# A change to a kernel

A Trainium2 kernel in Tile. Each change is traced through the code before it is run; then its result is given, and at the end why.

## The inputs

From the reference program:

~~~python
kernel_name = 'mk_adaln_ffn_d1_seqx_r2_9d275b'
~~~

The reference program's inputs, by name, type and shape:

~~~text
x: float32 [16, 512, 512]
fside_16xSxS_0: float32 [16, 512, 512]
cond_64: float32 [16, 64]
mask_BxS_bk0: bool [16, 512]
L0_cond_g_in: float32 [512]
L0_cond_null_attn_bias: float32 [16]
L0_cond_Wq: float32 [512, 1024]
L0_cond_Wkv: float32 [512, 128]
L0_cond_Wo: float32 [1024, 512]
L0_cond_g_out: float32 [512]
L0_ffn_norm_weight: float32 [512]
L0_ffn_router_weight: float32 [16, 512]
L0_ffn_router_bias: float32 [16]
L0_ffn_fc1_weight: float32 [16, 2048, 512]
L0_ffn_fc1_bias: float32 [16, 2048]
L0_ffn_fc2_weight: float32 [16, 512, 2048]
L0_ffn_fc2_bias: float32 [16, 512]
~~~

## The kernel

This version passes the check below. Parts that the changes do not touch are left out, as marked.

~~~python
from contextlib import ExitStack
import concourse.bass as bass
import concourse.tile as tile
from concourse import mybir
from concourse.masks import make_identity
from concourse._compat import with_exitstack
F32 = mybir.dt.float32
BF16 = mybir.dt.bfloat16
F16 = mybir.dt.float16
I32 = mybir.dt.int32
U8 = mybir.dt.uint8
AF = mybir.ActivationFunctionType
ALU = mybir.AluOpType
AX = mybir.AxisListType
PSUM = bass.MemoryType.PSUM
DRAM = bass.MemoryType.DRAM
P = 128
EPS = 1e-5
BIG = float(2.0**100)
@with_exitstack
def tile_adaln_ffn(
    ctx: ExitStack,
# ... lines 23 to 41 left out
):
    nc = tc.nc
    B, N, D = x.shape
    H = 2 * bias.shape[0]
    DH = null_kv.shape[1]
    E, _, F = fc1.shape
    NT = B * N
    TT = NT // P
    CAP = NT // E
    DC = D // P
    FC = F // P
    QB = N // P
    HP = H // 2
    NC = P // E
    CR = TT // NC
    G = CAP // P
# ... lines 58 to 61 left out
    SW = off[-1] + ext[-1]
    PB = 3 * (QB - 1) + QB
    toff = [sum(QB - k for k in range(kb)) for kb in range(QB)]
    TB = SW // P
    SQ = 32
    SN = P // SQ
    x_t = x.rearrange("b n d -> (b n) d")
    out_t = out.rearrange("b n d -> (b n) d")
    dram = ctx.enter_context(tc.tile_pool(name="dram", bufs=1, space=DRAM))
    table = dram.tile([NT, D], F32, name="table")
    gtab = dram.tile([NT, E], F32, name="gtab")
    ctab = dram.tile([E * TT, P], F32, name="ctab")
    causal = dram.tile([HP, P, 2, SW], F32, name="causal")
    keep = ctx.enter_context(tc.tile_pool(name="keep", bufs=1))
    ident = keep.tile([P, P], F32, name="ident")
    make_identity(nc, ident)
    lt = keep.tile([P, E, TT], F32, name="lt")
    ones = keep.tile([P, P], F32, name="ones")
    nc.vector.memset(ones, 1.0)
    same = keep.tile([P, P], F32, name="same")
# ... lines 82 to 90 left out
    ahead_of = keep.tile([P, P], F32, name="ahead_of")
# ... lines 92 to 95 left out
    same16 = keep.tile([P, P], F16, name="same16")
    nc.vector.tensor_copy(same16, same)
    ahead16 = keep.tile([P, P], F16, name="ahead16")
    nc.vector.tensor_copy(ahead16, ahead_of)
    bits = keep.tile([P, 31], I32, name="bits")
# ... lines 101 to 103 left out
        def __init__(self, engine):
            self.engine = engine
        def __getattr__(self, name):
            made = getattr(self.engine, name)
            return lambda *args, **kwargs: tc.keep_in_program_order(made(*args, **kwargs))
    te, ve, se, ge = [Pinned(a) for a in (nc.tensor, nc.vector, nc.scalar, nc.gpsimd)]
    with ExitStack() as st:
        const = st.enter_context(tc.tile_pool(name="const", bufs=1))
        work = st.enter_context(tc.tile_pool(name="work", bufs=2))
        xnp = st.enter_context(tc.tile_pool(name="xnp", bufs=QB))
        small = st.enter_context(tc.tile_pool(name="small", bufs=4))
        seq = st.enter_context(tc.tile_pool(name="seq", bufs=2))
        biasp = st.enter_context(tc.tile_pool(name="biasp", bufs=2))
        probs = st.enter_context(tc.tile_pool(name="probs", bufs=2))
        probd = st.enter_context(tc.tile_pool(name="probd", bufs=1))
        probt = st.enter_context(tc.tile_pool(name="probt", bufs=2))
        qap = st.enter_context(tc.tile_pool(name="qap", bufs=2))
        outp = st.enter_context(tc.tile_pool(name="outp", bufs=2 * HP - 2))
        ps_s = st.enter_context(tc.tile_pool(name="ps_s", bufs=4, space=PSUM))
        ps_t = st.enter_context(tc.tile_pool(name="ps_t", bufs=1, space=PSUM))
        ps_m = st.enter_context(tc.tile_pool(name="ps_m", bufs=3, space=PSUM))
        wkv_c = wkv.rearrange("(c p) n -> p c n", p=P)
        wvk_sb = const.tile([P, DC, 2 * DH], F32, name="wvk_sb")
        g_in_sb = const.tile([P, DC], F32, name="g_in_sb")
        wq_sb = const.tile([P, DC, H * DH], F32, name="wq_sb")
        nb_sb = const.tile([P, H], F32, name="nb_sb")
        nn_sb = const.tile([P, H], F32, name="nn_sb")
        vk_col = const.tile([P, 1], F32, name="vk_col")
        nv_col = const.tile([P, 1], F32, name="nv_col")
        wo_sb = const.tile([P, HP, D], F32, name="wo_sb")
        g_out_sb = const.tile([P, D], F32, name="g_out_sb")
        nw_sb = const.tile([P, D], F32, name="nw_sb")
        rw_sb = const.tile([P, DC, E], F32, name="rw_sb")
        rb_sb = const.tile([P, E], F32, name="rb_sb")
# ... lines 138 to 158 left out
        mhalf = const.tile([P, 1], F32, name="mhalf")
        nc.vector.memset(mhalf, -0.5)
        one_sb = const.tile([P, P], BF16, name="one_sb")
# ... lines 162 to 165 left out
        for i in range(2):
            km = const.tile([P, N], BF16, name=f"km{i}")
            nc.vector.memset(km, 0.0)
            kms.append(km)
        class Norm:
            def __init__(self, tag):
                self.tag = tag
            def column(self, name, n=1):
                return small.tile([P, n], F32, name=f"{self.tag}_{name}", tag=f"{self.tag}_{name}")
            def inv_sqrt(self, src, mul):
                t = self.column("t")
                ve.tensor_scalar(t, src, mul, EPS, ALU.mult, ALU.add)
                r = self.column("r")
                ge.tensor_tensor(r, t, mhalf, ALU.pow)
                return r
            def measure(self, src):
                self.src = src
                s6 = self.column("s6", nc.vector.BN_STATS_DIM)
                ve.bn_stats(s6, src)
                self.mv = self.column("mv", nc.vector.BN_AGGR_DIM)
                ve.bn_aggr(self.mv, s6)
                self.r = self.inv_sqrt(self.mv[:, 1:2], 1.0)
            def apply(self, dst):
                ve.tensor_scalar(dst, self.src, self.mv[:, 0:1], self.r, ALU.subtract, ALU.mult)
        def load_bias(p):
            bt = biasp.tile([P, 2, SW], F32, name=f"bias_{p}", tag="bias")
# ... lines 192 to 203 left out
        class Sequence:
            def __init__(self, b):
                self.b = b
                self.xts, self.xns, self.ots, self.xfs, self.zs, self.zps = {}, {}, [], {}, {}, {}
            def load(self, t):
                b = self.b
                rows = slice(b * N + t * P, b * N + (t + 1) * P)
                xt = work.tile([P, D], F32, name=f"x_{b}_{t}", tag="x")
                nc.sync.dma_start(out=xt, in_=x_t[rows, :])
                nc.sync.dma_start(out=out_t[rows, :], in_=xt)
                self.xts[t] = xt
            def turn(self, t):
                if t == 0:
                    self.xnt = seq.tile([P, DC, N], F32, name=f"xnt_{self.b}", tag="xnt")
                tp = ps_t.tile([P, DC, P], F32, name=f"xtp_{self.b}_{t}", tag="t")
                for c in range(DC):
                    te.transpose(tp[:, c, :], self.xns[t][:, c * P : (c + 1) * P], ident)
                ve.tensor_tensor(
                    self.xnt[:, :, t * P : (t + 1) * P], tp,
                    g_in_sb.unsqueeze(2).to_broadcast([P, DC, P]), ALU.mult,
                )
            def mask(self):
                m8 = small.tile([DH + 1, N], U8, name=f"m8_{self.b}", tag="m8", bufs=1)
                self.km = kms[self.b % 2]
                for r in (0, DH):
                    nc.sync.dma_start(out=m8[r : r + 1, :], in_=mask[self.b : self.b + 1, :])
                for r in (0, DH):
                    ve.tensor_scalar(
                        self.km[r : r + 1, :], m8[r : r + 1, :], BIG, -BIG, ALU.mult, ALU.add
                    )
            def keys_values(self, i):
                if i == 0:
                    self.ka = seq.tile([P, N], F32, name=f"ka_{self.b}", tag="ka")
                    self.vt = seq.tile([DH, N], F32, name=f"vt_{self.b}", tag="vt")
                toks = slice(i * N // 2, (i + 1) * N // 2)
                kp = ps_m.tile([P, N // 2], F32, name=f"kp_{self.b}_{i}", tag="m")
# ... lines 240 to 246 left out
            def turn_values(self):
                tp = ps_t.tile([P, QB, DH], F32, name=f"vtp_{self.b}", tag="t")
                for t in range(QB):
                    te.transpose(tp[:, t, :], self.vt[:, t * P : (t + 1) * P], ident[:DH, :DH])
                self.vp = seq.tile([P, QB, DH], F32, name=f"vp_{self.b}", tag="vp")
                se.copy(self.vp, tp)
            def project(self, t, i):
                b = self.b
                if i == 0:
                    self.zs[t] = work.tile([P, D], F32, name=f"z_{b}_{t}", tag="z")
                cols = slice(i * D // 2, (i + 1) * D // 2)
                op = ps_m.tile([P, D // 2], F32, name=f"op_{b}_{t}_{i}", tag="m")
# ... lines 259 to 266 left out
            def project_part(self, t, cs):
                b = self.b
                op = ps_m.tile([P, D], F32, name=f"opp_{b}_{t}_{cs[0]}", tag="m")
# ... lines 270 to 274 left out
                if cs[0] == 0:
                    self.zps[t] = xnp.tile([P, D], F32, name=f"zp_{b}_{t}", tag="xn")
# ... lines 277 to 280 left out
            def turn_router(self, t):
                b = self.b
                xf = self.xfs.pop(t)
                self.rp = ps_m.tile([P, DC, P], F32, name=f"xfp_{b}_{t}", tag="m")
                for c in range(DC):
                    te.transpose(self.rp[:, c, :], xf[:, c * P : (c + 1) * P], ident)
                self.xft = work.tile([P, DC, P], F32, name=f"xft_{b}_{t}", tag="xft")
                se.copy(self.xft, self.rp)
            def logits(self, t):
                lp = self.rp[:, 0, :E]
                for c in range(DC):
                    te.matmul(
                        lp, self.xft[:, c, :], rw_sb[:, c, :], start=(c == 0), stop=(c == DC - 1)
                    )
                ve.tensor_tensor(lt[:, :, self.b * QB + t], lp, rb_sb, ALU.add)
        class InNorm:
            def __init__(self, sq, t):
                self.sq, self.t, self.norm = sq, t, Norm("ln")
            def a(self):
                self.norm.measure(self.sq.xts.pop(self.t))
            def b(self):
                xn = xnp.tile([P, D], F32, name=f"xn_{self.sq.b}_{self.t}", tag="xn")
                self.norm.apply(xn)
                self.sq.xns[self.t] = xn
            def c(self):
                pass
            d = root = c
        class OutNorm:
            def __init__(self, sq, t):
                self.sq, self.t, self.norm = sq, t, Norm("lo")
            def a(self):
                self.z = self.sq.zs.pop(self.t)
                self.norm.measure(self.z)
            def b(self, tail=False):
                self.norm.apply(self.z)
                (ve if tail else ge).tensor_tensor(self.z, self.z, g_out_sb, ALU.mult)
            def c(self):
                sq, t = self.sq, self.t
                self.xf = work.tile([P, D], F32, name=f"xf_{sq.b}_{t}", tag="xf")
                self.ss = small.tile([P, 1], F32, name=f"ss_{sq.b}_{t}", tag="ss")
                se.activation(self.xf, self.z, AF.Square, accum_out=self.ss)
            def root(self):
                self.rr = Norm("rms").inv_sqrt(self.ss, 1.0 / D)
            def d(self):
                sq, t = self.sq, self.t
                ve.scalar_tensor_tensor(self.xf, self.z, self.rr, nw_sb, ALU.mult, ALU.mult)
                row = sq.b * N + t * P
                nc.sync.dma_start(out=table[row : row + P, :], in_=self.xf)
                sq.xfs[t] = self.xf
        class Pair:
            def __init__(self, sq, hp):
                self.sq, self.hp = sq, hp
                self.name = f"{sq.b}_{hp}"
                self.sps = {}
            def queries(self):
                qp = ps_m.tile([P, N], F32, name=f"qp_{self.name}", tag="m")
                for c in range(DC):
                    te.matmul(
                        qp, wq_sb[:, c, self.hp * P : (self.hp + 1) * P], self.sq.xnt[:, c, :],
                        start=(c == 0), stop=(c == DC - 1),
                    )
                    if c == DC // 2 - 1:
                        yield
                self.qa = qap.tile([P, N], F32, name=f"qa_{self.name}", tag="qa")
                se.activation(self.qa, qp, AF.Copy, scale=scale)
            def scores(self, *blocks):
                sq = self.sq
                sps = [
                    ps_s.tile([P, N], F32, name=f"sp_{self.name}_{j}_{blocks[0]}", tag="s")
# ... lines 350 to 367 left out
            def reduce(self, q, bias_t):
                if q == QB - 1:
                    self.pt = probs.tile([P, 2, PB, P], F32, name=f"p_{self.name}", tag="p")
                    self.nm = small.tile([P, 2, QB], F32, name=f"nm_{self.name}", tag="nm")
                    self.sm = small.tile([P, 2, QB], F32, name=f"sm_{self.name}", tag="sm")
                def blocks(a):
                    return a.rearrange("p (k c) -> p k c", c=P)
# ... lines 375 to 382 left out
            def row(self, j, q):
                return self.pt[:, j, q : q + 3 * q + 1 : 3, :]
            def exps(self, q):
                for j in range(2):
                    cols = self.row(j, q)
                    se.activation(
                        cols, cols, AF.Exp, bias=self.nm[:, j, q : q + 1], scale=-1.0,
                        accum_out=self.sm[:, j, q : q + 1],
                    )
            def sums(self):
                hp = self.hp
                ne = small.tile([P, 2, QB], F32, name=f"ne_{self.name}", tag="ne")
                ve.tensor_tensor(
                    ne, self.nm, nb_sb[:, 2 * hp : 2 * hp + 2].unsqueeze(2).to_broadcast([P, 2, QB]),
                    ALU.add,
                )
                se.activation(ne, ne, AF.Exp)
                ve.tensor_tensor(self.sm, self.sm, ne, ALU.add)
                self.rs = small.tile([P, 2, QB], F32, name=f"rs_{self.name}", tag="rs")
                ve.reciprocal(self.rs, self.sm)
            def normalize(self, *qs):
                for q in qs:
                    for j in range(2):
                        cols, r = self.row(j, q), self.rs[:, j, q : q + 1]
                        if q > 0:
                            se.activation(cols, cols, AF.Copy, scale=r)
                        else:
                            ve.tensor_scalar_mul(cols, cols, r)
            def turn(self):
                self.squares = probd.tile([P, SN, 2, TB, SQ], F32, name=f"sq_{self.name}", tag="sq")
                for at, to, n in ((0, 0, 7), (8, 7, 2), (12, 9, 1)):
                    for j in range(2):
                        ve.transpose(
                            self.squares[:, :, j, to : to + n, :].rearrange("p b n i -> p n b i"),
                            self.pt[:, j, at : at + n, :].rearrange("p n (b i) -> p n b i", i=SQ),
                        )
                self.ptt = probt.tile([P, SN, 2, TB, SQ], F32, name=f"pt_{self.name}", tag="pt")
            def move(self, engine, some):
                for i in some:
                    a, b = divmod(i, SN)
                    engine.dma_start(
                        out=self.ptt[b * SQ : (b + 1) * SQ, a],
                        in_=self.squares[a * SQ : (a + 1) * SQ, b],
                    )
            def turn_last(self):
                self.ptt = probt.tile([P, SN, 2, TB, SQ], F32, name=f"pt_{self.name}", tag="pt")
                for j in range(2):
                    for i, kbs in enumerate(((0,), (1,), (2, 3))):
                        todo = [(kb, q) for kb in kbs for q in range(kb, QB)]
                        pool, tag = ((ps_t, "t"), (ps_s, "s"))[i % 2]
                        tp = pool.tile([P, len(todo), P], F32, name=f"tp_{j}_{i}", tag=tag)
# ... lines 434 to 442 left out
            def attend(self):
                ap = ps_m.tile([P, N], F32, name=f"ap_{self.name}", tag="m")
# ... lines 445 to 453 left out
                ot = outp.tile([P, N], F32, name=f"ot_{self.name}", tag="ot")
                se.activation(ot, ap, AF.Identity, bias=nv_col)
                self.sq.ots.append(ot)
        def steps(*parts):
            for part in parts:
                if hasattr(part, "__next__"):
                    yield from part
                else:
                    part()
                yield
        def some(todo, n=None):
            while n is None or n > 0:
                if next(todo, todo) is todo:
                    return
                n = None if n is None else n - 1
        seqs = {b: Sequence(b) for b in range(B)}
        end = B - 1
        halves, norms, routes, first, ins, loads = {}, {}, {}, {}, {}, {}
# ... lines 472 to 497 left out
        for p, tiles in ins.items():
# ... lines 499 to 520 left out
        now, behind, turned, late = None, None, None, ()
# ... lines 522 to 592 left out
        ve, se, ge = nc.vector, nc.scalar, nc.gpsimd
# ... lines 594 to 604 left out
    wp1 = ctx.enter_context(tc.tile_pool(name="wp1", bufs=4))
    wp2 = ctx.enter_context(tc.tile_pool(name="wp2", bufs=4))
    w2t = ctx.enter_context(tc.tile_pool(name="w2t", bufs=1))
    rt = ctx.enter_context(tc.tile_pool(name="rt", bufs=1))
    FQ = 4
    FW = F // 2 // FQ
    def weights(e):
        w1, w2 = [], []
        for i in range(FQ):
            w = wp1.tile([P, DC, 2, FW], F32, name=f"w1_{e}_{i}", tag="w1")
            for h in range(2):
                at = h * F // 2 + i * FW
                nc.sync.dma_start(
                    out=w[:, :, h, :], in_=fc1[e, :, at : at + FW].rearrange("(c p) f -> p c f", p=P)
                )
            w1.append(w)
        for i in range(FQ):
            w = wp2.tile([P, 2, FW // P, D], F32, name=f"w2_{e}_{i}", tag="w2")
            for h in range(2):
                at = h * F // 2 + i * FW
                nc.sync.dma_start(
                    out=w[:, h], in_=fc2[e, at : at + FW, :].rearrange("(c p) d -> p c d", p=P)
                )
            w2.append(w)
        return w1, w2
    blk = rt.tile([P, E, G], F32, name="blk")
    ridx = rt.tile([P, E, G], I32, name="ridx")
    slot = rt.tile([P, G], F32, name="slot")
    nc.gpsimd.iota(slot, pattern=[[P, G]], base=0, channel_multiplier=1,
                   allow_small_or_imprecise_dtypes=True)
    e64 = rt.tile([P, E, G], F32, name="e64")
    nc.gpsimd.iota(e64, pattern=[[TT, E], [0, G]], base=0, channel_multiplier=0,
                   allow_small_or_imprecise_dtypes=True)
    b1_sb = rt.tile([P, E, FC], F32, name="b1_sb")
    nc.sync.dma_start(out=b1_sb, in_=fc1_b.rearrange("p (e c) -> p e c", e=E))
    sel = w2t.tile([P, CR, P], F32, name="sel", tag="t2")
    gate = w2t.tile([P, E, TT], F32, name="gate", tag="t3")
    first = weights(0)
    xg_p = ctx.enter_context(tc.tile_pool(name="xg_p", bufs=1))
    sp = ctx.enter_context(tc.tile_pool(name="sp", bufs=2))
    hid = ctx.enter_context(tc.tile_pool(name="hid", bufs=FC // 2))
    yp = ctx.enter_context(tc.tile_pool(name="yp", bufs=3))
    te, ve, ge = [Pinned(a) for a in (nc.tensor, nc.vector, nc.gpsimd)]
    def find(e):
        cg = sp.tile([P, G, P], F32, name=f"cg_{e}", tag="cg", bufs=1)
        for g in range(G):
            ge.indirect_dma_start(
                out=cg[:, g, :], out_offset=None, in_=ctab[:, :],
                in_offset=bass.IndirectOffsetOnAxis(ap=ridx[:, e, g : g + 1], axis=0),
            )
        return cg
    def fetch(e, cg):
        ve.tensor_tensor(cg, cg, slot.unsqueeze(2).to_broadcast([P, G, P]), ALU.is_le)
        wi = sp.tile([P, G], F32, name=f"wi_{e}", tag="wi")
        ve.tensor_reduce(wi, cg, AX.X, ALU.add)
        tok = sp.tile([P, G], I32, name=f"tok_{e}", tag="tok", bufs=3)
        ve.scalar_tensor_tensor(tok, blk[:, e, :], float(P), wi, ALU.mult, ALU.add)
        xg = xg_p.tile([P, G, D], F32, name=f"xg_{e}", tag="xg")
        for g in range(G):
            ge.indirect_dma_start(
                out=xg[:, g, :], out_offset=None, in_=table[:, :],
                in_offset=bass.IndirectOffsetOnAxis(ap=tok[:, g : g + 1], axis=0),
            )
        return tok, xg
    with ExitStack() as st:
        big = st.enter_context(tc.tile_pool(name="big", bufs=1))
        sm = st.enter_context(tc.tile_pool(name="sm", bufs=2))
        ps_c = st.enter_context(tc.tile_pool(name="ps_c", bufs=2, space=PSUM))
        ps_w = st.enter_context(tc.tile_pool(name="ps_w", bufs=2, space=PSUM))
        CN = CR * P
        l2 = big.tile([P, CR, P], F32, name="l2")
        lt_v = lt.rearrange("p e (c r) -> p (e c) r", r=CR)
        for i in range(CR // 4):
            tp = ps_w.tile([P, 4, P], F32, name=f"ltp_{i}", tag="w")
# ... lines 679 to 685 left out
        def count(flags, than, op, red):
            nc.vector.tensor_scalar(flags, l2, than, None, op, ALU.add, accum_out=red)
        gt = sel.rearrange("p r i -> p (r i)")
        cand = None
        for k in range(31, -1, -1):
            red = sm.tile([P, 1], F16, name=f"red_{k}", tag="red")
            count(gt, 0.0 if cand is None else cand.bitcast(F32), ALU.is_ge, red)
            cnt = ps_c.tile([P, 1], F32, name=f"cnt_{k}", tag="cnt")
            nc.tensor.matmul(cnt, same16, red, start=True, stop=True)
            nxt = sm.tile([P, 1], I32, name=f"cand_{k}", tag="cand", bufs=3)
# ... lines 696 to 698 left out
            else:
                if k > 0:
                    up = sm.tile([P, 1], I32, name=f"up_{k}", tag="up")
# ... lines 702 to 704 left out
                back = sm.tile([P, 1], I32, name=f"back_{k}", tag="back")
# ... lines 706 to 711 left out
        eq = big.tile([P, CN], F32, name="eq")
        red2 = sm.tile([P, 2], F16, name="red2")
        count(gt, thr, ALU.is_gt, red2[:, 0:1])
        count(eq, thr, ALU.is_equal, red2[:, 1:2])
        offp = ps_c.tile([P, 3], F32, name="offp", tag="offp", bufs=1)
        nc.tensor.matmul(offp[:, 0:2], ahead16, red2, start=True, stop=True)
        nc.tensor.matmul(offp[:, 2:3], same16, red2[:, 0:1], start=True, stop=True)
        offs = sm.tile([P, 2], F32, name="offs")
        nc.vector.tensor_copy(offs, offp[:, 0:2])
        room = sm.tile([P, 1], F32, name="room")
# ... lines 722 to 725 left out
        s_eq = big.tile([P, CN], F32, name="s_eq")
        ve.tensor_tensor_scan(s_eq, one_v, eq, 0.0, ALU.mult, ALU.add)
        upto = big.tile([P, CR, P], F32, name="upto")
# ... lines 729 to 735 left out
        def tile_ends(es):
# ... lines 737 to 742 left out
            ends = ps_w.tile([P, n, TT], F32, name=f"ends_{es.start}", tag="w")
# ... lines 744 to 748 left out
        def slot_tiles(e, ends):
            flags = hid.tile([P, G, TT], F32, name=f"flags_{e}", tag="h")
            ve.tensor_tensor(
                flags, ends.unsqueeze(1).to_broadcast([P, G, TT]),
                slot.unsqueeze(2).to_broadcast([P, G, TT]), ALU.is_le,
            )
            ve.tensor_reduce(blk[:, e, :], flags, AX.X, ALU.add)
            ve.tensor_tensor(ridx[:, e, :], blk[:, e, :], e64[:, e, :], ALU.add)
        slot_tiles(0, tile_ends(slice(0, 1))[:, 0, :])
        cg = find(0)
        groups = []
        for es in (slice(1, E // 2), slice(E // 2, E)):
            ends = tile_ends(es)
            kept = yp.tile([P, es.stop - es.start, TT], F32, name=f"kept_{es.start}", tag="y")
# ... lines 763 to 768 left out
        here = fetch(0, cg)
    xe_p = ctx.enter_context(tc.tile_pool(name="xe_p", bufs=1))
    up = ctx.enter_context(tc.tile_pool(name="up", bufs=2))
    hsp = ctx.enter_context(tc.tile_pool(name="hsp", bufs=FC // 4))
    ps_x = ctx.enter_context(tc.tile_pool(name="ps_x", bufs=1, space=PSUM))
    ps_a = ctx.enter_context(tc.tile_pool(name="ps_a", bufs=2, space=PSUM))
    ps_r = ctx.enter_context(tc.tile_pool(name="ps_r", bufs=3, space=PSUM))
    def other_slot_tiles(i):
        es, kept = groups[i]
        for g in range(G):
            flags = sp.tile([P, es.stop - es.start, TT], F32, name=f"flags_{i}_{g}", tag="cg", bufs=1)
            ve.tensor_scalar(flags, kept, slot[:, g : g + 1], None, ALU.is_le)
            ve.tensor_reduce(blk[:, es, g], flags, AX.X, ALU.add)
        ve.tensor_tensor(ridx[:, es, :], blk[:, es, :], e64[:, es, :], ALU.add)
    def over_e(a):
        return a.unsqueeze(1).to_broadcast([P, E, TT])
    def shares():
        top = sp.tile([P, TT], F32, name="top", bufs=1)
        ve.tensor_reduce(top, lt.rearrange("p e t -> p t e"), AX.X, ALU.max)
        ve.tensor_tensor(gate, lt, over_e(top), ALU.subtract)
        nc.scalar.activation(gate, gate, AF.Exp)
        yield
        gate_v = gate.rearrange("p e (c r) -> p r (e c)", r=CR)
        for i in range(CR // 4):
            tp = ps_x.tile([P, 4, P], F32, name=f"selp_{i}", tag="x")
            for r in range(4):
                te.transpose(tp[:, r, :], sel[:, 4 * i + r, :], ident)
            part = gate_v[:, 4 * i : 4 * i + 4, :]
            ve.tensor_tensor(part, part, tp, ALU.mult)
        yield
        gs = sp.tile([P, TT], F32, name="gs", bufs=1)
        ve.tensor_reduce(gs, gate.rearrange("p e t -> p t e"), AX.X, ALU.add)
        none = sp.tile([P, TT], F32, name="none", bufs=1)
        ve.tensor_scalar(none, gs, 0.0, None, ALU.is_equal)
        ve.tensor_tensor(gs, gs, none, ALU.add)
        ve.reciprocal(gs, gs)
        share = w2t.tile([P, TT, E], F32, name="share", tag="t4")
        ve.tensor_tensor(share.rearrange("p t e -> p e t"), gate, over_e(gs), ALU.mult)
        ge.dma_start(out=gtab.rearrange("(t p) e -> p t e", p=P), in_=share)
        yield
    HC, HD, HT = FC // 2, DC // 2, CAP // 2
    class Expert:
        def __init__(self, e, ws):
            self.e = e
            self.w1, self.w2 = ws
            self.sums, self.hs, self.hsums = {}, {}, {}
        def load_b2(self):
            self.b2 = sp.tile([P, D], F32, name=f"b2_{self.e}", tag="b2", bufs=1)
            nc.sync.dma_start(out=self.b2, in_=fc2_b[self.e].partition_broadcast(P))
        def turn(self, g):
            if g == 0:
                self.xe = xe_p.tile([P, DC, CAP], F32, name=f"xe_{self.e}", tag="xe")
            tp = ps_x.tile([P, DC, P], F32, name=f"xgp_{self.e}_{g}", tag="x")
            for c in range(DC):
                te.transpose(tp[:, c, :], self.xg[:, g, c * P : (c + 1) * P], ident)
            dst = self.xe[:, :, g * P : (g + 1) * P]
            if self.e == 0 and g % 2 == 1:
                nc.scalar.copy(dst, tp)
            else:
                ve.tensor_copy(dst, tp)
        def slot_sums(self):
            b = [[self.xe[:, i * HD : (i + 1) * HD, j * HT : (j + 1) * HT] for j in range(2)]
                 for i in range(2)]
            t = xe_p.tile([P, 3, HD, HT], F32, name=f"xt_{self.e}", tag="xt")
            t1, (t2, t3, t4) = b[0][1], [t[:, i] for i in range(3)]
            ve.tensor_tensor(t3, b[1][1], b[0][1], ALU.subtract)
            ve.tensor_tensor(t1, b[0][1], b[0][0], ALU.subtract)
            ve.tensor_tensor(t2, b[1][1], t1, ALU.subtract)
            ve.tensor_tensor(t4, b[1][0], t2, ALU.subtract)
            self.b, self.t = b, (t1, t2, t3, t4)
        def weight_sums(self, i):
            w = self.w1[i]
            a = [[w[:, k * HD : (k + 1) * HD, h] for k in range(2)] for h in range(2)]
            t = wp1.tile([P, 3, HD, FW], F32, name=f"ws_{self.e}_{i}", tag="ws", bufs=3)
            s1, (s2, s3, s4) = a[1][0], [t[:, i] for i in range(3)]
            ve.tensor_tensor(s3, a[0][0], a[1][0], ALU.subtract)
            ve.tensor_tensor(s1, a[1][0], a[1][1], ALU.add)
            ve.tensor_tensor(s2, s1, a[0][0], ALU.subtract)
            ve.tensor_tensor(s4, a[0][1], s2, ALU.subtract)
            self.sums[i] = a, (s1, s2, s3, s4)
        def first_layer(self, f):
            i, k = divmod(f, HC // FQ)
            a, (s1, s2, s3, s4) = self.sums[i]
            b, (t1, t2, t3, t4) = self.b, self.t
            cols = slice(k * P, (k + 1) * P)
            name = f"{self.e}_{f}"
            def product(out, w, x, start=True):
                for c in range(HD):
                    te.matmul(
                        out, w[:, c, cols], x[:, c, :],
                        start=start and c == 0, stop=(c == HD - 1), skip_group_check=not start,
                    )
            def bank(pool, tag):
                return pool.tile([P, HT], F32, name=f"{tag}_{name}_{len(self.hs)}", tag=tag)
            pa, pb, pc = bank(ps_a, "pa"), bank(ps_r, "r"), bank(ps_a, "pc")
            product(pa, a[0][0], b[0][0])
            product(pb, s2, t2)
            u2 = up.tile([P, HT], F32, name=f"u2_{name}", tag="u2")
            nc.scalar.copy(u2, pa)
            ve.tensor_tensor(u2, u2, pb, ALU.add)
            product(pc, s1, t1)
            pd = bank(ps_r, "r")
            product(pd, s3, t3)
            u3 = up.tile([P, HT], F32, name=f"u3_{name}", tag="u3")
            ve.tensor_tensor(u3, u2, pd, ALU.add)
            m, r = divmod(f, 2)
            if r == 0:
                self.hs[m] = [
                    hid.tile([P, 2, CAP], F32, name=f"h_{self.e}_{h}_{m}", tag="h") for h in range(2)
                ]
            low, high = [h[:, r] for h in self.hs[m]]
            ve.tensor_tensor(high[:, HT:], u3, pc, ALU.add)
            pe = bank(ps_r, "r")
            product(pe, a[1][1], t4)
            ve.tensor_tensor(high[:, :HT], u3, pe, ALU.add)
            product(pa, a[0][1], b[1][0], start=False)
            product(pc, s4, b[1][1], start=False)
            ve.tensor_tensor(low[:, HT:], u2, pc, ALU.add)
            lb, hb = [b1_sb[:, self.e, h * HC + f : h * HC + f + 1] for h in range(2)]
            nc.scalar.activation(low[:, :HT], pa, AF.Gelu, bias=lb)
            nc.scalar.activation(high, high, AF.Gelu, bias=hb)
            nc.scalar.activation(low[:, HT:], low[:, HT:], AF.Gelu, bias=lb)
        def hidden_sums(self, m):
            low, high = self.hs[m]
            a = [[h[:, :, j * HT : (j + 1) * HT] for h in (low, high)] for j in range(2)]
            t = hsp.tile([P, 3, 2, HT], F32, name=f"hs_{self.e}_{m}", tag="hs")
            s1, (s2, s3, s4) = a[1][0], [t[:, i] for i in range(3)]
            ve.tensor_tensor(s3, a[0][0], a[1][0], ALU.subtract)
            ve.tensor_tensor(s1, a[1][0], a[1][1], ALU.add)
            ve.tensor_tensor(s2, s1, a[0][0], ALU.subtract)
            ve.tensor_tensor(s4, a[0][1], s2, ALU.subtract)
            self.hsums[m] = a, (s1, s2, s3, s4)
        def second_sums(self, m):
            w = self.w2[m]
            b = [[w[:, h, :, j * D // 2 : (j + 1) * D // 2] for j in range(2)] for h in range(2)]
            if m == 0:
                self.t2 = [
                    w2t.tile([P, FQ, FW // P, D // 2], F32, name=f"w2t_{self.e}_{i}", tag=f"t{i}")
                    for i in (2, 3, 4)
                ]
                self.bs = {}
            t1, (t2, t3, t4) = b[0][1], [t[:, m] for t in self.t2]
            ge.tensor_tensor(t3, b[1][1], b[0][1], ALU.subtract)
            ve.tensor_tensor(t1, b[0][1], b[0][0], ALU.subtract)
            ve.tensor_tensor(t2, b[1][1], t1, ALU.subtract)
            ge.tensor_tensor(t4, b[1][0], t2, ALU.subtract)
            self.bs[m] = b, (t1, t2, t3, t4)
        def second_layer(self, i, beside):
            hs, ws = self.hsums, self.bs
            name = f"{self.e}_{i}"
            done = 0
            def product(out, pick_h, pick_w, start=True):
                nonlocal done
                for k in range(HC):
                    m, r = divmod(k, 2)
                    te.matmul(
                        out, pick_h(*hs[m])[:, r, i * P : (i + 1) * P], pick_w(*ws[m])[:, r, :],
                        start=start and k == 0, stop=(k == HC - 1), skip_group_check=not start,
                    )
                done += 1
                for part in beside.get(done, ()):
                    part()
            def bank(pool, tag):
                return pool.tile([P, D // 2], F32, name=f"{tag}_y_{name}_{done}", tag=tag)
            def finish(half, y):
                ve.tensor_tensor(y, y, self.b2, ALU.add)
                g = half * G // 2 + i
                nc.scalar.activation(y, y, AF.Copy, scale=self.gg[:, g, self.e : self.e + 1])
                ge.indirect_dma_start(
                    out=out_t,
                    out_offset=bass.IndirectOffsetOnAxis(ap=self.tok[:, g : g + 1], axis=0),
                    in_=y[:, :], in_offset=None, compute_op=ALU.add,
                )
            lo, hi = slice(0, D // 2), slice(D // 2, D)
            pa, pb, pc = bank(ps_a, "pa"), bank(ps_r, "r"), bank(ps_a, "pc")
            product(pa, lambda a, s: a[0][0], lambda b, t: b[0][0])
            product(pb, lambda a, s: s[1], lambda b, t: t[1])
            u2 = up.tile([P, D // 2], F32, name=f"u2_y_{name}", tag="u2")
            nc.scalar.copy(u2, pa)
            ve.tensor_tensor(u2, u2, pb, ALU.add)
            product(pc, lambda a, s: s[0], lambda b, t: t[0])
            pd = bank(ps_r, "r")
            product(pd, lambda a, s: s[2], lambda b, t: t[2])
            u3 = up.tile([P, D // 2], F32, name=f"u3_y_{name}", tag="u3")
            ve.tensor_tensor(u3, u2, pd, ALU.add)
            y1 = yp.tile([P, D], F32, name=f"y1_{name}", tag="y")
            ve.tensor_tensor(y1[:, hi], u3, pc, ALU.add)
            pe = bank(ps_r, "r")
            product(pe, lambda a, s: a[1][1], lambda b, t: t[3])
            ve.tensor_tensor(y1[:, lo], u3, pe, ALU.add)
            finish(1, y1)
            product(pa, lambda a, s: a[0][1], lambda b, t: b[1][0], start=False)
            y0 = yp.tile([P, D], F32, name=f"y0_{name}", tag="y")
            nc.scalar.copy(y0[:, lo], pa)
            product(pc, lambda a, s: s[3], lambda b, t: b[1][1], start=False)
            ve.tensor_tensor(y0[:, hi], u2, pc, ALU.add)
            finish(0, y0)
    now = Expert(0, first)
    now.tok, now.xg = here
    now.weight_sums(0)
    for g in range(G):
        now.turn(g)
    now.slot_sums()
    share = shares()
    cgs = {1: find(1)}
    for e in range(E):
        nxt = None
        now.load_b2()
        if e + 1 < E:
            nxt = Expert(e + 1, weights(e + 1))
        def next_tokens():
            if nxt:
                nxt.tok, nxt.xg = fetch(e + 1, cgs.pop(e + 1))
        def gates():
            now.gg = sp.tile([P, G, E], F32, name=f"gg_{e}", tag="gg")
            for g in range(G):
                ge.indirect_dma_start(
                    out=now.gg[:, g, :], out_offset=None, in_=gtab[:, :],
                    in_offset=bass.IndirectOffsetOnAxis(ap=now.tok[:, g : g + 1], axis=0),
                )
        def sums(i):
            return lambda: now.weight_sums(i)
        def some_share():
            next(share)
        def hidden(m):
            return lambda: now.hidden_sums(m)
        def second(m):
            return lambda: now.second_sums(m)
        after = (
            {0: (sums(1),), 1: (some_share, hidden(0)), 2: (sums(2),), 3: (sums(3), hidden(1)),
             4: (some_share,), 5: (some_share, gates, hidden(2), second(0)),
             6: (second(1), next_tokens, second(2)), 7: (hidden(3), second(3))} if e == 0
            else {0: (gates,), 1: (hidden(0),), 2: (sums(3),), 3: (hidden(1), second(0)),
                  4: (second(1), next_tokens), 5: (second(2), hidden(2)), 6: (second(3),),
                  7: (hidden(3),)}
        )
        for f in range(HC):
            now.first_layer(f)
            for part in after.get(f, ()):
                part()
        besides = [{}, {}]
        def find_next():
            cgs[e + 2] = find(e + 2)
        if e == 0:
            besides[0].update({1: [lambda: other_slot_tiles(0)], 3: [lambda: other_slot_tiles(1)]})
        if nxt:
            def turn(g):
                return lambda: nxt.turn(g)
            def sums_ahead(i):
                return lambda: nxt.weight_sums(i)
            for i, n, part in (
                (0, 3, find_next if e + 2 < E else None), (0, 2, turn(0)), (0, 4, turn(1)), (0, 6, turn(2)), (0, 7, turn(3)),
                (1, 1, nxt.slot_sums), (1, 2, sums_ahead(0)), (1, 4, sums_ahead(1)),
                (1, 6, sums_ahead(2)),
            ):
                if part:
                    besides[i].setdefault(n, []).append(part)
        for i in range(2):
            now.second_layer(i, besides[i])
        now = nxt
def kernel(**inputs):
# ... lines 1030 to 1032 left out
    def a(name):
        return np.asarray(inputs[name])
    E, F, D = a("L0_ffn_fc1_weight").shape
    bias = a("fside_16xSxS_0")
    bias = bias.reshape(bias.shape[0] // 2, 2, -1, P, bias.shape[2])
    bias = np.concatenate(
        [bias[:, :, q, :, : P * (q + 1)] for q in range(bias.shape[2])], axis=-1
    ).transpose(0, 2, 1, 3)
# ... lines 1041 to 1060 left out
    arrays, args = {}, []
    for name, value in given:
        value = np.ascontiguousarray(value)
        arrays[f"in_{name}_dram"] = value
        args.append(
            nc.dram_tensor(
# ... lines 1067 to 1069 left out
    args.append(
        nc.dram_tensor("out_0_dram", a("x").shape, mybir.dt.float32, kind="ExternalOutput").ap()
# ... lines 1072 to 1077 left out
~~~

## The check

Each version is built for the chip and then run in the instruction-level simulator with its race detector on. The run must end, and the outputs must be finite and agree with the reference within bounds. A version can fail by a data race, a semaphore race, a deadlock, NaN or inf, wrong values, a read of memory that it has not written, or a refusal by the build. The simulator fills memory that was never written with NaN and refuses most reads of bytes that still belong to an earlier tile. Tile gives a tile its slot at its first write; tiles of one tag take their slots in the order in which the code first writes them, while other ready work may be reordered; a deadlock over slots is found when the kernel is built. The race detector takes semaphore waits and drains, with what follows from them, as order. Queue order serves between TensorE's matmuls and transposes, except in the row-tile case below; on another engine it does not order a compute instruction's write after an earlier compute instruction's read, whatever the distance. It also counts as data races, when nothing orders them, two engines on one PSUM bank and 32-partition quadrant, reads included; two matmuls from different row tiles of one tiling mode into one bank and quadrant; and two Pool instructions in which different Q7 cores both read or both write the same 16 partitions, the cores being counted from each operand's start partition. A wait on an engine's compute instruction covers its earlier compute instructions. Most reads of SBUF or PSUM bytes last written under another tensor's name are refused, padding included.

## Change 1, to the kernel above

~~~diff
--- before.py
+++ after.py
@@ -653,19 +653,35 @@
                 in_offset=bass.IndirectOffsetOnAxis(ap=ridx[:, e, g : g + 1], axis=0),
             )
         return cg
-    def fetch(e, cg):
+    def locate(e, cg):
         ve.tensor_tensor(cg, cg, slot.unsqueeze(2).to_broadcast([P, G, P]), ALU.is_le)
         wi = sp.tile([P, G], F32, name=f"wi_{e}", tag="wi")
         ve.tensor_reduce(wi, cg, AX.X, ALU.add)
         tok = sp.tile([P, G], I32, name=f"tok_{e}", tag="tok", bufs=3)
         ve.scalar_tensor_tensor(tok, blk[:, e, :], float(P), wi, ALU.mult, ALU.add)
+        return tok
+    def fetch(e, tok):
         xg = xg_p.tile([P, G, D], F32, name=f"xg_{e}", tag="xg")
         for g in range(G):
             ge.indirect_dma_start(
                 out=xg[:, g, :], out_offset=None, in_=table[:, :],
                 in_offset=bass.IndirectOffsetOnAxis(ap=tok[:, g : g + 1], axis=0),
             )
-        return tok, xg
+        return xg
+    HC, HD, HT = FC // 2, DC // 2, CAP // 2
+    def weight_sums(e, i, w):
+        a = [[w[:, k * HD : (k + 1) * HD, h] for k in range(2)] for h in range(2)]
+        t = wp1.tile([P, 3, HD, FW], F32, name=f"ws_{e}_{i}", tag="ws", bufs=3)
+        s1, (s2, s3, s4) = a[1][0], [t[:, n] for n in range(3)]
+        return (a, (s1, s2, s3, s4)), [
+            lambda: ve.tensor_tensor(s3, a[0][0], a[1][0], ALU.subtract),
+            lambda: ve.tensor_tensor(s1, a[1][0], a[1][1], ALU.add),
+            lambda: ve.tensor_tensor(s2, s1, a[0][0], ALU.subtract),
+            lambda: ve.tensor_tensor(s4, a[0][1], s2, ALU.subtract),
+        ]
+    def each(todo):
+        for part in todo:
+            part()
     with ExitStack() as st:
         big = st.enter_context(tc.tile_pool(name="big", bufs=1))
         sm = st.enter_context(tc.tile_pool(name="sm", bufs=2))
@@ -766,9 +782,16 @@
         ve.tensor_tensor(eq, eq, s_eq, ALU.mult)
         ve.tensor_tensor(gt, gt, eq, ALU.add)
         slot_tiles(1, groups[0][1][:, 0, :])
-        here = fetch(0, cg)
+        first_sums = {}
+        first_sums[0], todo = weight_sums(0, 0, first[0][0])
+        each(todo)
+        here = locate(0, cg)
+        here = here, fetch(0, here)
+        for i in (1, 2):
+            first_sums[i], todo = weight_sums(0, i, first[0][i])
+            each(todo)
     xe_p = ctx.enter_context(tc.tile_pool(name="xe_p", bufs=1))
-    up = ctx.enter_context(tc.tile_pool(name="up", bufs=2))
+    up = ctx.enter_context(tc.tile_pool(name="up", bufs=1))
     hsp = ctx.enter_context(tc.tile_pool(name="hsp", bufs=FC // 4))
     ps_x = ctx.enter_context(tc.tile_pool(name="ps_x", bufs=1, space=PSUM))
     ps_a = ctx.enter_context(tc.tile_pool(name="ps_a", bufs=2, space=PSUM))
@@ -806,7 +829,6 @@
         ve.tensor_tensor(share.rearrange("p t e -> p e t"), gate, over_e(gs), ALU.mult)
         ge.dma_start(out=gtab.rearrange("(t p) e -> p t e", p=P), in_=share)
         yield
-    HC, HD, HT = FC // 2, DC // 2, CAP // 2
     class Expert:
         def __init__(self, e, ws):
             self.e = e
@@ -837,67 +859,68 @@
             ve.tensor_tensor(t4, b[1][0], t2, ALU.subtract)
             self.b, self.t = b, (t1, t2, t3, t4)
         def weight_sums(self, i):
-            w = self.w1[i]
-            a = [[w[:, k * HD : (k + 1) * HD, h] for k in range(2)] for h in range(2)]
-            t = wp1.tile([P, 3, HD, FW], F32, name=f"ws_{self.e}_{i}", tag="ws", bufs=3)
-            s1, (s2, s3, s4) = a[1][0], [t[:, i] for i in range(3)]
-            ve.tensor_tensor(s3, a[0][0], a[1][0], ALU.subtract)
-            ve.tensor_tensor(s1, a[1][0], a[1][1], ALU.add)
-            ve.tensor_tensor(s2, s1, a[0][0], ALU.subtract)
-            ve.tensor_tensor(s4, a[0][1], s2, ALU.subtract)
-            self.sums[i] = a, (s1, s2, s3, s4)
-        def first_layer(self, f):
-            i, k = divmod(f, HC // FQ)
-            a, (s1, s2, s3, s4) = self.sums[i]
+            self.sums[i], todo = weight_sums(self.e, i, self.w1[i])
+            return todo
+        def first_layer(self, m, beside):
+            a, (s1, s2, s3, s4) = self.sums[m]
             b, (t1, t2, t3, t4) = self.b, self.t
-            cols = slice(k * P, (k + 1) * P)
-            name = f"{self.e}_{f}"
+            name = f"{self.e}_{m}"
             def product(out, w, x, start=True):
-                for c in range(HD):
-                    te.matmul(
-                        out, w[:, c, cols], x[:, c, :],
-                        start=start and c == 0, stop=(c == HD - 1), skip_group_check=not start,
-                    )
-            def bank(pool, tag):
-                return pool.tile([P, HT], F32, name=f"{tag}_{name}_{len(self.hs)}", tag=tag)
-            pa, pb, pc = bank(ps_a, "pa"), bank(ps_r, "r"), bank(ps_a, "pc")
+                for r in range(2):
+                    for c in range(HD):
+                        te.matmul(
+                            out[:, r, :], w[:, c, r * P : (r + 1) * P], x[:, c, :],
+                            start=start and c == 0, stop=(c == HD - 1), skip_group_check=not start,
+                        )
+            def bank(pool, tag, of):
+                return pool.tile([P, 2, HT], F32, name=f"{of}_{name}", tag=tag)
+            def gelu(a, h, r):
+                f = h * HC + 2 * m + r
+                nc.scalar.activation(a[0], a[1], AF.Gelu, bias=b1_sb[:, self.e, f : f + 1])
+            each(beside[0])
+            pa, pb, pc = bank(ps_a, "pa", "pa"), bank(ps_r, "r", "pb"), bank(ps_a, "pc", "pc")
             product(pa, a[0][0], b[0][0])
             product(pb, s2, t2)
-            u2 = up.tile([P, HT], F32, name=f"u2_{name}", tag="u2")
+            u2 = up.tile([P, 2, HT], F32, name=f"u2_{name}", tag="u2")
             nc.scalar.copy(u2, pa)
             ve.tensor_tensor(u2, u2, pb, ALU.add)
+            each(beside[1])
             product(pc, s1, t1)
-            pd = bank(ps_r, "r")
+            pd = bank(ps_r, "r", "pd")
             product(pd, s3, t3)
-            u3 = up.tile([P, HT], F32, name=f"u3_{name}", tag="u3")
+            u3 = up.tile([P, 2, HT], F32, name=f"u3_{name}", tag="u3")
             ve.tensor_tensor(u3, u2, pd, ALU.add)
-            m, r = divmod(f, 2)
-            if r == 0:
-                self.hs[m] = [
-                    hid.tile([P, 2, CAP], F32, name=f"h_{self.e}_{h}_{m}", tag="h") for h in range(2)
-                ]
-            low, high = [h[:, r] for h in self.hs[m]]
-            ve.tensor_tensor(high[:, HT:], u3, pc, ALU.add)
-            pe = bank(ps_r, "r")
+            low, high = self.hs[m] = [
+                hid.tile([P, 2, CAP], F32, name=f"h_{self.e}_{h}_{m}", tag="h") for h in range(2)
+            ]
+            left, right = slice(0, HT), slice(HT, CAP)
+            ve.tensor_tensor(high[:, :, right], u3, pc, ALU.add)
+            each(beside[2])
+            pe = bank(ps_r, "r", "pe")
             product(pe, a[1][1], t4)
-            ve.tensor_tensor(high[:, :HT], u3, pe, ALU.add)
+            ve.tensor_tensor(high[:, :, left], u3, pe, ALU.add)
+            each(beside[3])
             product(pa, a[0][1], b[1][0], start=False)
             product(pc, s4, b[1][1], start=False)
-            ve.tensor_tensor(low[:, HT:], u2, pc, ALU.add)
-            lb, hb = [b1_sb[:, self.e, h * HC + f : h * HC + f + 1] for h in range(2)]
-            nc.scalar.activation(low[:, :HT], pa, AF.Gelu, bias=lb)
-            nc.scalar.activation(high, high, AF.Gelu, bias=hb)
-            nc.scalar.activation(low[:, HT:], low[:, HT:], AF.Gelu, bias=lb)
+            ve.tensor_tensor(low[:, :, right], u2, pc, ALU.add)
+            for r in range(2):
+                gelu((high[:, r, :], high[:, r, :]), 1, r)
+            for r in range(2):
+                gelu((low[:, r, left], pa[:, r, :]), 0, r)
+            for r in range(2):
+                gelu((low[:, r, right], low[:, r, right]), 0, r)
         def hidden_sums(self, m):
             low, high = self.hs[m]
             a = [[h[:, :, j * HT : (j + 1) * HT] for h in (low, high)] for j in range(2)]
             t = hsp.tile([P, 3, 2, HT], F32, name=f"hs_{self.e}_{m}", tag="hs")
             s1, (s2, s3, s4) = a[1][0], [t[:, i] for i in range(3)]
-            ve.tensor_tensor(s3, a[0][0], a[1][0], ALU.subtract)
-            ve.tensor_tensor(s1, a[1][0], a[1][1], ALU.add)
-            ve.tensor_tensor(s2, s1, a[0][0], ALU.subtract)
-            ve.tensor_tensor(s4, a[0][1], s2, ALU.subtract)
             self.hsums[m] = a, (s1, s2, s3, s4)
+            return [
+                lambda: ve.tensor_tensor(s3, a[0][0], a[1][0], ALU.subtract),
+                lambda: ve.tensor_tensor(s1, a[1][0], a[1][1], ALU.add),
+                lambda: ve.tensor_tensor(s2, s1, a[0][0], ALU.subtract),
+                lambda: ve.tensor_tensor(s4, a[0][1], s2, ALU.subtract),
+            ]
         def second_sums(self, m):
             w = self.w2[m]
             b = [[w[:, h, :, j * D // 2 : (j + 1) * D // 2] for j in range(2)] for h in range(2)]
@@ -908,11 +931,13 @@
                 ]
                 self.bs = {}
             t1, (t2, t3, t4) = b[0][1], [t[:, m] for t in self.t2]
-            ge.tensor_tensor(t3, b[1][1], b[0][1], ALU.subtract)
-            ve.tensor_tensor(t1, b[0][1], b[0][0], ALU.subtract)
-            ve.tensor_tensor(t2, b[1][1], t1, ALU.subtract)
-            ge.tensor_tensor(t4, b[1][0], t2, ALU.subtract)
             self.bs[m] = b, (t1, t2, t3, t4)
+            return [
+                lambda: ve.tensor_tensor(t3, b[1][1], b[0][1], ALU.subtract),
+                lambda: ve.tensor_tensor(t1, b[0][1], b[0][0], ALU.subtract),
+                lambda: ve.tensor_tensor(t2, b[1][1], t1, ALU.subtract),
+                lambda: ve.tensor_tensor(t4, b[1][0], t2, ALU.subtract),
+            ]
         def second_layer(self, i, beside):
             hs, ws = self.hsums, self.bs
             name = f"{self.e}_{i}"
@@ -965,20 +990,26 @@
             finish(0, y0)
     now = Expert(0, first)
     now.tok, now.xg = here
-    now.weight_sums(0)
+    now.sums = first_sums
     for g in range(G):
         now.turn(g)
     now.slot_sums()
     share = shares()
-    cgs = {1: find(1)}
+    cgs, toks = {1: find(1)}, {}
+    def some_share():
+        next(share)
     for e in range(E):
         nxt = None
         now.load_b2()
         if e + 1 < E:
             nxt = Expert(e + 1, weights(e + 1))
+        def place(n):
+            if n < E:
+                toks[n] = locate(n, cgs.pop(n))
         def next_tokens():
             if nxt:
-                nxt.tok, nxt.xg = fetch(e + 1, cgs.pop(e + 1))
+                nxt.tok = toks.pop(e + 1)
+                nxt.xg = fetch(e + 1, nxt.tok)
         def gates():
             now.gg = sp.tile([P, G, E], F32, name=f"gg_{e}", tag="gg")
             for g in range(G):
@@ -986,43 +1017,44 @@
                     out=now.gg[:, g, :], out_offset=None, in_=gtab[:, :],
                     in_offset=bass.IndirectOffsetOnAxis(ap=now.tok[:, g : g + 1], axis=0),
                 )
-        def sums(i):
-            return lambda: now.weight_sums(i)
-        def some_share():
-            next(share)
-        def hidden(m):
-            return lambda: now.hidden_sums(m)
-        def second(m):
-            return lambda: now.second_sums(m)
-        after = (
-            {0: (sums(1),), 1: (some_share, hidden(0)), 2: (sums(2),), 3: (sums(3), hidden(1)),
-             4: (some_share,), 5: (some_share, gates, hidden(2), second(0)),
-             6: (second(1), next_tokens, second(2)), 7: (hidden(3), second(3))} if e == 0
-            else {0: (gates,), 1: (hidden(0),), 2: (sums(3),), 3: (hidden(1), second(0)),
-                  4: (second(1), next_tokens), 5: (second(2), hidden(2)), 6: (second(3),),
-                  7: (hidden(3),)}
-        )
-        for f in range(HC):
-            now.first_layer(f)
-            for part in after.get(f, ()):
-                part()
+        if e == 0:
+            now.first_layer(0, ([some_share], now.weight_sums(3), [], []))
+            now.first_layer(1, ([some_share], now.hidden_sums(0), [some_share], []))
+            gates()
+            t = [now.second_sums(m) for m in range(FQ)]
+            hs = now.hidden_sums(1)
+            now.first_layer(2, (t[0][:3], [lambda: place(1)] + t[1][:1], t[1][1:3] + hs[:1], hs[1:3]))
+            next_tokens()
+            h2 = now.hidden_sums(2)
+            now.first_layer(3, (hs[3:] + t[2][:2], t[2][2:3] + t[3][:3], h2[:2], h2[2:]))
+            late = [part[3] for part in t]
+        else:
+            gates()
+            next_tokens()
+            ws, t = now.weight_sums(3), now.second_sums(0)
+            now.first_layer(0, (ws[:2], ws[2:], t[:2], t[2:]))
+            for m in range(1, FQ):
+                t, hs = now.second_sums(m), now.hidden_sums(m - 1)
+                now.first_layer(m, (t[:2], t[2:] + hs[:2], hs[2:3], hs[3:]))
+            late = []
+        each(now.hidden_sums(FQ - 1) + late)
         besides = [{}, {}]
-        def find_next():
-            cgs[e + 2] = find(e + 2)
+        def beside(i, n, part, *args):
+            besides[i].setdefault(n, []).append(lambda: part(*args))
+        def find_late():
+            if e + 2 < E:
+                cgs[e + 2] = find(e + 2)
         if e == 0:
-            besides[0].update({1: [lambda: other_slot_tiles(0)], 3: [lambda: other_slot_tiles(1)]})
+            beside(0, 1, other_slot_tiles, 0)
+            beside(0, 2, other_slot_tiles, 1)
         if nxt:
-            def turn(g):
-                return lambda: nxt.turn(g)
-            def sums_ahead(i):
-                return lambda: nxt.weight_sums(i)
-            for i, n, part in (
-                (0, 3, find_next if e + 2 < E else None), (0, 2, turn(0)), (0, 4, turn(1)), (0, 6, turn(2)), (0, 7, turn(3)),
-                (1, 1, nxt.slot_sums), (1, 2, sums_ahead(0)), (1, 4, sums_ahead(1)),
-                (1, 6, sums_ahead(2)),
-            ):
-                if part:
-                    besides[i].setdefault(n, []).append(part)
+            for g, n in enumerate((2, 4, 6, 7)):
+                beside(0, n, nxt.turn, g)
+            beside(0, 3, find_late)
+            beside(1, 1, nxt.slot_sums)
+            for i, n in enumerate((2, 4, 6)):
+                beside(1, n, lambda i: each(nxt.weight_sums(i)), i)
+            beside(1, 5, place, e + 2)
         for i in range(2):
             now.second_layer(i, besides[i])
         now = nxt
~~~

### Trace

1. Hunks, in diff order.
- `fetch` splits into `locate` (writes `cg`, `wi`, `tok`) and `fetch` (writes `xg`). `HC, HD, HT` and a module-level `weight_sums` move up; the latter returns four delayed Vector operations on a `ws` tile (pool `wp1`, `bufs=3`). `each` runs such a list.
- Expert 0's sums 0, 1 and 2 are made before the routing scope closes.
- `up` goes from `bufs=2` to `bufs=1`.
- `first_layer` handles two 128-column blocks per call. PSUM tiles become `[P, 2, HT]`, and four `beside` lists are run inside the call.
- `hidden_sums` and `second_sums` return lists. Two Pool operations move to Vector.
- The main loop gets a new schedule with `place`, `next_tokens`, `find_late` and `late`.

2. Sizes. Keys up to 7 in the old `after` give HC = 8, so FC = 16, F = 2048 and FW = 256. `turn(0..3)` gives G = 4, CAP = 512 and HT = 256. `ps_m.tile([P, D])` held in one bank and the four turns fit D = 512, so DC = 4 and HD = 2. A `[P, 2, HT]` F32 tile is 2·256·4 = 2048 bytes, exactly one bank. Banks: `ps_x` 1, `ps_a` 2+2, `ps_r` 3, in all 8, as before.

3. `up`: before, two tags × 2 × 1 KiB; now two tags × 1 × 2 KiB. The total is equal. `ws` was already in `wp1` with the same shape and three slots; no growth.

4. `locate` and `tok`: can `tok_{e+2}` overwrite a live one? `place` for e+2 runs at `(1, 5)` of expert e, while `tok_e` and `tok_{e+1}` are live. That is three tiles in `bufs=3`. Closed.

5. `cg` has one slot. The order is `find(1)`, `place(1)` in call 2 of expert 0, `other_slot_tiles` 0 and 1 at `(0,1)` and `(0,2)`, `find_late` at `(0,3)`, `place` at `(1,5)`. Each holder is read out before the next writer is issued, and `ridx` for expert 2 is made before `find(2)`. No cycle there.

6. `share` generator: three `some_share` calls precede `gates()`, so `gtab` is written before it is gathered. `sel`, `gate` and `share` hold tags t2, t3, t4; the first writes of the new w2t tiles come in call 2 or later, after all three stages. Closed.

7. `second_sums` and `late`, for expert 0: operations 0..2 of every m run in calls 2 and 3, and operation 3 follows in `late`, before `second_layer`. t4 = b[1][0] − t2 still sees its inputs. `hidden_sums(1)` is run as `hs[:1]`, `hs[1:3]`, `hs[3:]`, in order. All complete.

8. `ws` slots, by hand for expert 0. The printed lines
`for i in (1, 2): first_sums[i], todo = weight_sums(0, i, first[0][i])` and the preceding `weight_sums(0, 0, ...)` run all writes of `ws_0_0`, `ws_0_1` and `ws_0_2`. With `bufs=3`, every slot is taken.

9. Then `now.first_layer(0, ([some_share], now.weight_sums(3), [], []))`. The fourth tile, `ws_0_3`, gets its slot at its first write, `ve.tensor_tensor(s3, a[0][0], a[1][0], ALU.subtract)`, which runs at `each(beside[1])`. It needs the slot of `ws_0_0`, `ws_0_1` or `ws_0_2`. Call 0 uses `self.sums[0]`, so the other two are used still later, in calls 1 and 2. Could `ws_0_0` be free by then?

10. Reads of `ws_0_0` in call 0: `product(pb, s2, t2)` before `each(beside[1])`; after it, `product(pd, s3, t3)` and `product(pc, s4, b[1][1], start=False)`. So `ws_0_0` is released only when the last of these has run. Can TensorE run on alone while Vector waits?

11. `te` and `ve` are `Pinned`, hence `tc.keep_in_program_order`. Vector's order is: u2 add, four `ws_0_3` operations, u3 add, `ve.tensor_tensor(high[:, :, right], u3, pc, ALU.add)`, and so on. TensorE may do `pc`, `pd`, even `pe` (third `r` slot) and the second `pa`. The second `pc` product writes the bank that the `high` right-half add must first read, a write after a read.

12. The circle is: first write of `ws_0_3` waits for the release of `ws_0_0`; that waits for the s4 matmuls into `pc`; those wait for the Vector read of `pc`; that read stands behind the `ws_0_3` write in Vector's pinned order. Nothing outside the circle opens it. The old code called `sums(3)` after f = 3, when both blocks of sum 0 (f = 0, 1) were complete, so it had no such circle.

13. The same occurs for later experts: `sums_ahead` fills three slots, and `ws[:2]` runs at `beside[0]` of call 0, before any product of that call.

14. A second place: the bits in `pa`. `product` with start runs r = 0, c = 0, 1 and then r = 1, c = 0 with `start=True`. The Trainium skill's PSUM page says the first-matmul flag clears the bits of the whole 2 KiB bank on the quadrants written, data untouched. So the r = 1 start clears the bits of the r = 0 columns. The later `product(pa, a[0][1], b[1][0], start=False)` then overwrites r = 0 at c = 0 rather than adding, losing a[0][0]·b[0][0]; `pc` suffers likewise. That would give finite wrong values if the kernel ever ran.

15. Other new operands: both inputs of the in-place u2 add are one SBUF and one PSUM; the Gelu bias is a `[P, 1]` column of `b1_sb`. The moved w2 sums on Vector are SBUF tensors starting at partition 0. Legal.

16. Weighing: the slot circle of step 12 is fixed by pinned orders, so it holds on every schedule, and a deadlock over slots is found when the kernel is built. The lost partial sums of step 14 would show only after a run, which is never reached. The forecast is a deadlock at the first write of `ws_0_3`.

Verdict before the run: it deadlocks (chance of passing: 2 in 100).

### Result

The version deadlocked.

~~~text
DeadlockException: Deadlock detected!
Tile b2_1_19130 (needed by I-19131, InstDMACopy from kernel.py::839) is waiting for a slot of tag 'b2' of pool 'sp' (bufs=1); all of that tag's slots are held by b2_0_18555.
Tile w2_1_0_18569 (needed by I-18570, InstDMACopy from kernel.py::625) is waiting for a slot of tag 'w2' of pool 'wp2' (bufs=4); all of that tag's slots are held by w2_0_0_18037, w2_0_1_18040, w2_0_2_18043, w2_0_3_18046.
Tile ws_0_3_18581 (needed by I-18600, InstTensorTensor from kernel.py::108) is waiting for a slot of tag 'ws' of pool 'wp1' (bufs=3); all of that tag's slots are held by ws_0_0_18457, ws_0_1_18480, ws_0_2_18485.
Tile w1_1_1_18560 (needed by I-18561, InstDMACopy from kernel.py::617) is waiting for a slot of tag 'w1' of pool 'wp1' (bufs=4); all of that tag's slots are held by w1_0_1_18028, w1_0_2_18031, w1_0_3_18034, w1_1_0_18557.
If the tiles on a line above must be live at the same time, raise bufs= for their tag or give some of them another tag.
  line 1105, in kernel: with tile.TileContext(nc) as tc:
~~~

## Trying a fix

Steps 8 to 13 found it: `ws_0_3_18581` waits at I-18600 while `ws_0_0_18457`, `ws_0_1_18480` and `ws_0_2_18485` hold all three slots. The `weight_sums(3)` writes must follow call 0 for every expert. Step 14's bank-wide clear in `product` is mended too.

~~~diff
--- before.py
+++ after.py
@@ -871,5 +871,6 @@
                         te.matmul(
                             out[:, r, :], w[:, c, r * P : (r + 1) * P], x[:, c, :],
-                            start=start and c == 0, stop=(c == HD - 1), skip_group_check=not start,
+                            start=start and r == 0 and c == 0, stop=(c == HD - 1),
+                            skip_group_check=not start or r > 0,
                         )
             def bank(pool, tag, of):
@@ -1019,6 +1020,6 @@
                 )
         if e == 0:
-            now.first_layer(0, ([some_share], now.weight_sums(3), [], []))
-            now.first_layer(1, ([some_share], now.hidden_sums(0), [some_share], []))
+            now.first_layer(0, ([some_share], [], [], []))
+            now.first_layer(1, ([some_share], now.hidden_sums(0), [some_share], now.weight_sums(3)))
             gates()
             t = [now.second_sums(m) for m in range(FQ)]
@@ -1033,8 +1034,9 @@
             next_tokens()
             ws, t = now.weight_sums(3), now.second_sums(0)
-            now.first_layer(0, (ws[:2], ws[2:], t[:2], t[2:]))
+            now.first_layer(0, ([], [], t[:2], t[2:]))
             for m in range(1, FQ):
                 t, hs = now.second_sums(m), now.hidden_sums(m - 1)
-                now.first_layer(m, (t[:2], t[2:] + hs[:2], hs[2:3], hs[3:]))
+                now.first_layer(m, (ws[:2] + t[:2], ws[2:] + t[2:] + hs[:2], hs[2:3], hs[3:]))
+                ws = []
             late = []
         each(now.hidden_sums(FQ - 1) + late)
~~~

In call 1 the last reader of sum 0 no longer depends on a later Vector instruction, so its slot frees, and sum 3 is ready before call 3. Slot counts and space stay the same. With one start per bank, r = 1 finds clear bits and overwrites, and both halves keep their bits for the second products. The main risk is a check that takes that first r = 1 matmul as a read of stale bytes. Chance of passing: 80 in 100.

The patched version passed the check.

The pass confirms that the patched schedule has no slot circle and that the check accepts the first `r = 1` matmul without a start. It was not run on a chip. No run tested the `product` hunk alone. "Must follow call 0" is too strong: to avoid the circle, sum 3's first write only has to follow call 0's read in `ve.tensor_tensor(high[:, :, right], u3, pc, ALU.add)`. The patch cures the fault, giving up sum 3's place within call 0.

## Why change 1 failed

The check states that a tile takes its slot at its first write. It follows that on a pinned engine that write must not precede an instruction on which the release of every possible slot depends. Before the change, `3: (sums(3), hidden(1))` for expert 0 and `2: (sums(3),)` for later experts came after f = 1, when both blocks of sum 0 (f = 0, 1) were issued.

On a chip. The build stops while the instructions are being ordered, so no program exists and nothing reaches a chip.

The trace in hindsight. The forecast was right. Steps 8 to 12 decided it and hold; the message confirms the tag, the tile and its holders. Two steps misdescribe the code. Step 1 calls `weight_sums` module-level and puts its four operations on a `ws` tile; it is defined inside the kernel function, and the operation that makes `s1` works on the `w1` tile alone. Step 13 names `sums_ahead`, which the change deletes; in the changed code the three slots are filled by `beside(1, n, lambda i: each(nxt.weight_sums(i)), i)`. The circle for later experts follows from the code, and no run showed it separately; the patched version changes that schedule too. Step 14's lost partial sums were not seen in a run either. The Trainium skill's PSUM page supports them, and the patched version avoids them with `start=start and r == 0 and c == 0`, which clears the bits of each bank once.

To carry over. When a tile's first write is moved into the middle of a pinned sequence, list who holds its tag's slots at that point, and check that at least one of them can be released without any later instruction of the same pinned engine.
